# State-space sequence generation, then a tower with autocorrelation and low-rank expert projections

A Trainium2 kernel in raw Bass, and a series of changes to it. Each change is traced through the code, then its result is given.

`tables` loads the parameters and builds per-part factors, the operand scales and the router product `kq`. `generate` then runs 16 blocks of eight rows: the vector, Pool and scalar engines prepare factors and waves, the tensor engine multiplies them into `ps`, one PSUM bank per row, and the scalar engine copies `ps` to `kst`, which the sync queue stores by halves to DRAM. `tower` runs a software pipeline over 64 items, with steps numbered `2 * r + u` from -3, in which each step works on several items at once: normalisation, a folded DFT and its inverse, gathers at selected lags, and split-fp16 products for the base and low-rank projections. Counting semaphores between the engines and DMA queues order the hand-overs inside each phase, and `drain` separates dependent vector operations.

## The inputs

The reference program's inputs, by name, type and shape:

~~~text
x: float32 [64, 128, 64, 2]
L0_tok_log_dt: float32 [128, 2]
L0_tok_Lambda: float32 [64, 2]
L0_ffn_W_org: float32 [1024, 1024]
L0_ffn_lora_down: float32 [8, 1024, 64]
L0_ffn_lora_up: float32 [8, 64, 1024]
L0_ffn_lora_keys: float32 [8, 128]
L0_ffn_Wq: float32 [128, 1024]
~~~

## The kernel

This version passes the check below. Parts that the changes do not touch are left out, as marked.

~~~python
from contextlib import ExitStack
import numpy as np
import concourse.bass as bass
from concourse import mybir
F32 = mybir.dt.float32
F16 = mybir.dt.float16
U32 = mybir.dt.uint32
I32 = mybir.dt.int32
ALU = mybir.AluOpType
ACT = mybir.ActivationFunctionType
AX = mybir.AxisListType.X
P = 128
NT = 64
H = 128
N = 64
L = 1024
HALF = L // 2
PARTS = 4
PART = L // PARTS
E, R, KEY = 8, 64, 128
ER = E * R
IC = L // P
RC = ER // P
WH = IC // 2
Q = 256
M = 257
MS = 258
ROW = 2 * L
LN_EPS = 1e-5
REC_EPS = 1e-7
TOP = 2.0 ** 13
DOWN_TOP = 2.0 ** 9
ROUND = 12582912.0
TURN = 6.283185
SCORE = KEY ** -0.5
HB = 8
NB = H // HB
GATHERS = 5
GROW, SIGN, PHASE, SHIFT = range(4)
def split16(a):
    hi = a.astype(np.float16)
    return hi, (a - hi.astype(np.float64)).astype(np.float16)
def dft_constants():
    w = 2 * np.pi / L
    l0, l1 = np.arange(Q)[:, None], np.arange(1, Q + 1)[:, None]
    even, odd = 2 * np.arange(Q)[None] + 2, 2 * np.arange(Q)[None] + 1
    re_even = np.cos(w * (l0 * even % L)) - np.cos(w * (Q * even % L))
    re_odd = np.cos(w * (l0 * odd % L))
# ... lines 49 to 57 left out
def vit_tower(nc, wre, wim, log_dt, lam, w_org, down, up, keys, wq, fwd_c, inv_c, eye, out):
    with ExitStack() as ctx:
        def sb(name, shape, dt=F32):
            return ctx.enter_context(nc.sbuf_tensor(name, shape, dt))
        k_rows = nc.dram_tensor("k_rows", (NT * H, L), F32, kind="Internal").ap()
# ... lines 63 to 78 left out
        half_loaded = ctx.enter_context(nc.semaphore("half_loaded"))
# ... lines 80 to 82 left out
def tables(nc, v):
# ... lines 84 to 88 left out
    with ExitStack() as ctx:
        def sb(name, shape, dt=F32):
            return ctx.enter_context(nc.sbuf_tensor(name, shape, dt))
        def sem(name):
            return ctx.enter_context(nc.semaphore(name))
# ... lines 94 to 110 left out
        th = sb("th", [P, 2, H])
        ein = sb("ein", [P, PARTS, H])
        ex = sb("ex", [P, PARTS, H])
        ang = sb("ang", [P, 4 + 2 * PARTS, H])
        whole = sb("whole", [P, 4 + 2 * PARTS, H])
        sn = sb("sn", [P, 4 + 2 * PARTS, H])
        rot = sb("rot", [P, 2, PARTS, H])
        wk = [sb(f"wk{i}", [P, 2, H]) for i in range(6)]
        re, im = sb("re", [P, 2, H]), sb("im", [P, 2, H])
        q = [sb(f"q{i}", [P, H]) for i in range(10)]
        prod = sb("prod", [P, 4, PARTS, H])
        ps_kq = ctx.enter_context(nc.psum_tensor("ps_kq", [P, IC * E], F32))
        ps_sums = ctx.enter_context(nc.psum_tensor("ps_sums", [P, 3], F32))
        w_loaded, down_loaded, up_loaded = sem("w_loaded"), sem("down_loaded"), sem("up_loaded")
        const_loaded = sem("const_loaded")
        wq_loaded = sem("wq_loaded")
        kq_done = sem("kq_done")
        fills_ready = sem("fills_ready")
        sums_ready = sem("sums_ready")
        total_ready = sem("total_ready")
# ... lines 131 to 139 left out
        def _(sp):
            sp.dma_start(dt[:, 0, :], log_dt[0:1, :].partition_broadcast(P)).then_inc(small_loaded, 16)
            sp.dma_start(dt[:, 1, :], log_dt[1:2, :].partition_broadcast(P)).then_inc(small_loaded, 16)
            sp.dma_start(lamf[:, :], lam).then_inc(small_loaded, 16)
            sp.dma_start(wqf[:, :], wq).then_inc(wq_loaded, 16)
            sp.dma_start(keysf[:, :], keys).then_inc(wq_loaded, 16)
            sp.dma_start(wf[:, :, :], w_chunks).then_inc(w_loaded, 16)
            sp.dma_start(df[:, :, :], down.rearrange("(c p) o -> p c o", p=P)).then_inc(down_loaded, 16)
            sp.dma_start(uf[:, :, :], up.rearrange("(c p) o -> p c o", p=P)).then_inc(up_loaded, 16)
            sp.dma_start(ident[:, :], v["eye"]).then_inc(const_loaded, 16)
            sp.dma_start(fwd[:, :, :, :], v["fwd_c"]).then_inc(const_loaded, 16)
            sp.dma_start(inv[:, :, :, :], v["inv_c"]).then_inc(const_loaded, 16)
            sp.dma_start(half[:, :, :], w_chunks[:, 0:WH]).then_inc(half_loaded, 16)
            sp.wait_ge(const_loaded, 48)
        @block.tensor
        def _(pe):
            pe.wait_ge(wq_loaded, 32)
            for c in range(IC):
                last = nc.tensor.matmul(ps_kq[:, c * E:(c + 1) * E], wqf[:, c * P:(c + 1) * P], keysf[:, :],
                                        start=True, stop=True)
            last.then_inc(kq_done, 1)
            pe.wait_ge(fills_ready, 2)
            pe.wait_ge(sums_ready, 3)
            nc.tensor.matmul(ps_sums[:, :], ones[:, :], sums[:, :], start=True, stop=True).then_inc(total_ready, 1)
        @block.gpsimd
        def _(pool):
            nc.gpsimd.iota(pos[:, :], [[1, PART]], base=0, channel_multiplier=0,
                           allow_small_or_imprecise_dtypes=True).then_inc(pos_ready, 1)
            nc.gpsimd.memset(ones[:, :], 1.0).then_inc(fills_ready, 1)
            nc.gpsimd.memset(one_half[:, :], 0.5).then_inc(fills_ready, 1)
            pool.wait_ge(fills_ready, 2)
            pool.wait_ge(total_copied, 1)
            nc.gpsimd.tensor_tensor(root[:, :], total[:, :], one_half[:, :], ALU.pow).then_inc(root_ready, 1)
        @block.scalar
        def _(act):
            act.wait_ge(small_loaded, 48)
            nc.scalar.activation(dt[:, :, :], dt[:, :, :], ACT.Exp).then_inc(dt_ready, 1)
            act.wait_ge(args_ready, 1)
            nc.scalar.activation(th[:, :, :], tin[:, :, :], ACT.Tanh).then_inc(funcs_ready, 1)
            nc.scalar.activation(ex[:, :, :], ein[:, :, :], ACT.Exp).then_inc(funcs_ready, 1)
            nc.scalar.activation(sn[:, :, :], ang[:, :, :], ACT.Sin, scale=TURN).then_inc(funcs_ready, 1)
            act.wait_ge(kq_done, 1)
            nc.scalar.activation(kq[:, :, :], ps_kq[:, :].rearrange("p (c e) -> p c e", e=E), ACT.Copy)
            for k, (t, arrived) in enumerate(((wf, w_loaded), (df, down_loaded), (uf, up_loaded))):
                flat = t[:, :, :].rearrange("p a b -> p (a b)")
                act.wait_ge(arrived, 16)
                nc.scalar.activation(flat, flat, ACT.Square, accum_out=sums[:, k:k + 1]).then_inc(sums_ready, 1)
        @block.vector
        def _(dve):
            V = nc.vector
            def ts(out, in0, a, b=None, op0=ALU.mult, op1=ALU.bypass):
                return V.tensor_scalar(out, in0, a, b, op0, op1)
            V.memset(side[:, :], 0.0)
            dve.drain()
            V.memset(side[0:N, PHASE:PHASE + 1], 0.25)
            dve.wait_ge(small_loaded, 48)
            ts(side[:, GROW:GROW + 1], lamf[:, 0:1], 0.0, None, ALU.is_gt)
            dve.drain()
            ts(side[:, SIGN:SIGN + 1], side[:, GROW:GROW + 1], -2.0, 1.0, ALU.mult, ALU.add)
            for a in range(PARTS):
                ts(side[:, SHIFT + a:SHIFT + a + 1], side[:, GROW:GROW + 1], -float(L - PART), float(PART * a),
                   ALU.mult, ALU.add)
            dve.wait_ge(pos_ready, 1)
            ts(power[:, 0:1], side[:, GROW:GROW + 1], -float(PART - 1))
            dve.drain()
            ts(pos[:, :], pos[:, :], power[:, 0:1], None, ALU.add)
# ... lines 206 to 208 left out
            dve.drain()
            ts(zneg[:, :, :], z[:, :, :], side[:, SIGN:SIGN + 1])
            V.tensor_copy(zr[:, :], z[:, 0])
            ts(turns[:, :], z[:, 1], 1.0 / (2 * np.pi))
            dve.drain()
            for k, times in enumerate((1, L)):
                ts(tin[:, k], zneg[:, 0], 0.5 * times)
                ts(ang[:, 2 * k], zneg[:, 1], times / (4 * np.pi))
                ts(ang[:, 2 * k + 1], zneg[:, 1], times / (4 * np.pi), 0.25, ALU.mult, ALU.add)
            for a in range(PARTS):
                f = side[:, SHIFT + a:SHIFT + a + 1]
                ts(ein[:, a], z[:, 0], f)
                ts(ang[:, 4 + 2 * a], turns[:, :], f)
# ... lines 222 to 245 left out
            dve.drain()
            V.scalar_tensor_tensor(q[2][:, :], re[:, 1], lr, q[0][:, :], ALU.mult, ALU.subtract)
            V.scalar_tensor_tensor(q[3][:, :], re[:, 1], li, q[1][:, :], ALU.mult, ALU.add)
            dve.drain()
# ... lines 250 to 258 left out
            V.reciprocal(q[1][:, :], q[0][:, :])
            V.tensor_tensor(q[2][:, :], q[6][:, :], q[7][:, :], ALU.add)
            V.tensor_tensor(q[3][:, :], q[8][:, :], q[9][:, :], ALU.subtract)
            dve.drain()
            V.tensor_tensor(q[4][:, :], q[2][:, :], q[1][:, :], ALU.mult)
            V.tensor_tensor(q[5][:, :], q[3][:, :], q[1][:, :], ALU.mult)
            V.tensor_tensor(rot[:, 0], ex[:, :, :], sn[:, 5:4 + 2 * PARTS:2], ALU.mult)
            V.tensor_tensor(rot[:, 1], ex[:, :, :], sn[:, 4:4 + 2 * PARTS:2], ALU.mult)
            dve.drain()
            for k, (part, turn) in enumerate(((4, 0), (5, 1), (4, 1), (5, 0))):
                V.tensor_tensor(prod[:, k], q[part][:, :].unsqueeze(1).broadcast_to([P, PARTS, H]), rot[:, turn], ALU.mult)
            dve.drain()
            low, upp = slice(0, N), slice(N, P)
            V.tensor_tensor(s1[low], prod[low, 0], prod[low, 1], ALU.subtract)
            V.tensor_tensor(s2[upp], prod[upp, 1], prod[upp, 0], ALU.subtract)
            V.scalar_tensor_tensor(s1[upp], prod[upp, 2], -1.0, prod[upp, 3], ALU.mult, ALU.subtract)
            V.scalar_tensor_tensor(s2[low], prod[low, 2], -1.0, prod[low, 3], ALU.mult, ALU.subtract)
            dve.wait_ge(total_ready, 1)
            ts(total[:, :], ps_sums[:, :], 2.0 ** -80, None, ALU.max).then_inc(total_copied, 1)
            dve.wait_ge(root_ready, 1)
            V.tensor_scalar(power[:, :].bitcast(I32), root[:, :].bitcast(I32), 0x7F800000, None, ALU.bitwise_and)
            dve.drain()
            V.reciprocal(limit[:, 0:3], power[:, :])
            dve.drain()
            ts(scale[:, 1:2], limit[:, 1:2], DOWN_TOP)
            ts(limit[:, 3:4], limit[:, 0:1], TOP)
            dve.drain()
            V.scalar_tensor_tensor(scale[:, 2:3], limit[:, 2:3], TOP, scale[:, 1:2], ALU.mult, ALU.mult)
            dve.drain()
            V.tensor_tensor(scale[:, 0:1], limit[:, 3:4], scale[:, 2:3], ALU.min)
            dve.drain()
            V.scalar_tensor_tensor(scale[:, 2:3], scale[:, 0:1], 1.0 / DOWN_TOP, power[:, 1:2], ALU.mult, ALU.mult)
            V.reciprocal(scale[:, 3:4], scale[:, 0:1])
def generate(nc, v):
    zr, turns, s1, s2, pos, side = (v[k] for k in ("zr", "turns", "s1", "s2", "pos", "side"))
    wre, wim, by_half = v["wre"], v["wim"], v["by_half"]
    w16, scale, half, half_loaded = v["w16"], v["scale"], v["half"], v["half_loaded"]
    HG = HB // 2
    with ExitStack() as ctx:
        def sb(name, shape, dt=F32):
            return ctx.enter_context(nc.sbuf_tensor(name, shape, dt))
        def sem(name):
            return ctx.enter_context(nc.semaphore(name))
        wa = sb("wa", [P, 2, HB, N])
        wb = sb("wb", [P, 2, HB, N])
        pr = sb("pr", [P, HB, 2, 2, N])
# ... lines 305 to 312 left out
        ps = ctx.enter_context(nc.psum_tensor("ps_k", [P, HB, HALF], F32))
# ... lines 314 to 327 left out
        def blocks(eng, body):
            body(0, 0)
            body(0, 1)
            with eng.Fori(1, NB // 2) as r:
                body(r, 0)
                body(r, 1)
        def has(r, u, off):
            return not isinstance(r, int) or 2 * r + u + off >= 0
        def upto(eng, sm, r, u, off, per=1, short=0):
            if isinstance(r, int):
                if 2 * r + u + off >= 0:
                    eng.wait_ge(sm, per * (2 * r + u + off + 1) - short)
            else:
                eng.wait_ge(sm, r * (2 * per) + per * (u + off + 1) - short)
        def rows_of(r, u):
            b = (2 * r + u) * HB if isinstance(r, int) else r * (2 * HB) + u * HB
            return bass.ds(b, HB)
        def factor(t, r, u, a):
            return t[:, a, rows_of(r, u)].unsqueeze(2).broadcast_to([P, HB, N])
        @block.sync
        def _(sp):
            def load_next(r, u):
                static = isinstance(r, int)
                h2 = (2 * r + u + 2) * HB if static else sp.snap(r * (2 * HB) + (u + 2) * HB)
                need = 2 * r + u + 1 if static else sp.snap(r * 2 + (u + 1))
                for w_s, src in ((wa, wre), (wb, wim)):
                    sp.wait_ge(wp_ready, need)
                    sp.dma_start(w_s[:, u], src[:, bass.ds(h2, HB), :]).then_inc(w_loaded[u], 16)
            def store(r, u, off):
                def number(per, add):
                    add += (u + off) * per
                    return 2 * r * per + add if isinstance(r, int) else sp.snap(r * (2 * per) + add)
                rows = [number(HB, g * HG) for g in range(2)]
                need = [number(HB, (g + 1) * HG) for g in range(2)]
                for g in range(2):
                    for a in range(2):
                        sp.wait_ge(copied, need[g])
                        sp.dma_start(by_half[a, :, bass.ds(rows[g], HG), :],
                                     kst[a * N:(a + 1) * N, g]).then_inc(stored[g], 16)
            for u in range(2):
                for w_s, src in ((wa, wre), (wb, wim)):
                    sp.dma_start(w_s[:, u], src[:, u * HB:(u + 1) * HB, :]).then_inc(w_loaded[u], 16)
            for u in range(2):
                load_next(0, u)
            with sp.Fori(1, NB // 2 - 1) as r:
                for u in range(2):
                    load_next(r, u)
                    store(r, u, -2)
            for b in range(NB - 4, NB):
                store(b // 2, b % 2, 0)
            for g in range(2):
                sp.wait_ge(stored[g], 32 * NB)
        @block.gpsimd
        def _(pool):
            def body(r, u):
                upto(pool, wp_ready, r, u, -1)
                pool.wait_ge(w_loaded[u], 32 * (r + 1) if isinstance(r, int) else r * 32 + 32)
                for a in range(PARTS):
                    nc.gpsimd.tensor_tensor(pr[:, :, a % 2, a // 2], wb[:, u], factor(s2, r, u, a), ALU.mult)\
                        .then_inc(pr_ready, 1)
                upto(pool, whole_ready, r, u, 0)
                nc.gpsimd.tensor_tensor(ang[:, u], ang[:, u], whole[:, :, :], ALU.subtract).then_inc(part_ready, 1)
            blocks(pool, body)
        @block.scalar
        def _(act):
            def copies(r, u, off):
                for j in range(HB):
                    upto(act, k_done, r, u, off, 2, 1 - j // HG)
                    if j % HG == 0:
                        upto(act, stored[j // HG], r, u, off - 1, 32)
                    nc.scalar.activation(kst[:, j // HG, j % HG], ps[:, j], ACT.Copy).then_inc(copied, 1)
            def body(r, u):
                upto(act, par_ready, r, u, 0)
                upto(act, wave_ready, r, u, -2)
                for j in range(HB):
                    last = nc.scalar.activation(amp[:, u, j], pos[:, :], ACT.Exp, scale=zrb[:, u, j:j + 1])
                last.then_inc(exp_done, 1)
                if has(r, u, -2):
                    copies(r, u, -2)
                upto(act, part_ready, r, u, 0)
                nc.scalar.activation(ang[:, u], ang[:, u], ACT.Sin, scale=TURN).then_inc(sin_done, 1)
            blocks(act, body)
            copies(NB // 2, 0, -2)
            act.wait_ge(half_loaded, 16)
            for c in range(WH):
                nc.scalar.activation(w16[:, 0, c], half[:, c], ACT.Copy, scale=scale[:, 0:1]).then_inc(w_hi, 1)
            copies(NB // 2, 0, -1)
        @block.vector
        def _(dve):
            V = nc.vector
            def angles(r, u):
                upto(dve, exp_done, r, u, -2)
                V.tensor_copy(zrb[:, u], zr[:, rows_of(r, u)])
                V.tensor_copy(tub[:, u], turns[:, rows_of(r, u)])
                dve.drain().then_inc(par_ready, 1)
                for j in range(HB):
                    V.tensor_scalar(ang[:, u, j], pos[:, :], tub[:, u, j:j + 1], side[:, PHASE:PHASE + 1],
                                    ALU.mult, ALU.add)
                dve.drain()
                upto(dve, part_ready, r, u, -1)
                V.tensor_scalar(whole[:, :, :], ang[:, u], ROUND, -ROUND, ALU.add, ALU.add).then_inc(whole_ready, 1)
            def wave(r, u, off):
                w = (u + off) % 2
                upto(dve, k_done, r, u, off - 2, 2)
                upto(dve, exp_done, r, u, off)
                upto(dve, sin_done, r, u, off)
                V.tensor_tensor(wav[:, w], amp[:, w], ang[:, w], ALU.mult).then_inc(wave_ready, 1)
            def stationary(r, u):
                dve.wait_ge(w_loaded[u], 32 * (r + 1) if isinstance(r, int) else r * 32 + 32)
                upto(dve, k_done, r, u, -2, 2)
                for a in range(PARTS):
                    V.tensor_tensor(wp[:, u, :, a % 2, a // 2], wa[:, u], factor(s1, r, u, a), ALU.mult)
                dve.drain()
                upto(dve, pr_ready, r, u, 0, PARTS)
                V.tensor_tensor(wp[:, u], wp[:, u], pr[:, :], ALU.add).then_inc(wp_ready, 1)
            def body(r, u):
                angles(r, u)
                if has(r, u, -1):
                    wave(r, u, -1)
                stationary(r, u)
            blocks(dve, body)
            wave(NB // 2, 0, -1)
            for c in range(WH):
                dve.wait_ge(w_hi, c + 1)
                V.scalar_tensor_tensor(w16[:, 1, c], half[:, c], scale[:, 0:1], w16[:, 0, c], ALU.mult, ALU.subtract)
        @block.tensor
        def _(pe):
            def body(r, u):
                upto(pe, wp_ready, r, u, 0)
                upto(pe, wave_ready, r, u, 0)
                for j in range(HB):
                    if j % HG == 0:
                        upto(pe, copied, r, u, -1, HB, HB - HG - j)
                    for q in range(2):
                        last = nc.tensor.matmul(ps[:, j, q * PART:(q + 1) * PART],
                                                wp[:, u, j, q].rearrange("p a c -> p (a c)"), wav[:, u, j],
                                                start=True, stop=True)
                    if j % HG == HG - 1:
                        last.then_inc(k_done, 1)
            blocks(pe, body)
def tower(nc, v):
    ident, w16, d16, kq, fwd, inv, scale = (v[k] for k in ("ident", "w16", "d16", "kq", "fwd", "inv", "scale"))
    k_rows, out_rows, down, up = v["k_rows"], v["out_rows"], v["down"], v["up"]
    half, half_loaded = v["half"], v["half_loaded"]
    w_chunks = v["w_org"].rearrange("(c p) o -> p c o", p=P)
    twice = [nc.dram_tensor(f"k_twice{u}", (H * ROW, 1), F32, kind="Internal").ap() for u in range(2)]
    copies = [t.rearrange("(h w n) o -> w h (n o)", h=H, w=2) for t in twice]
    with ExitStack() as ctx:
        def sb(name, shape, dt=F32):
            return ctx.enter_context(nc.sbuf_tensor(name, shape, dt))
        def sem(name):
            return ctx.enter_context(nc.semaphore(name))
# ... lines 480 to 529 left out
        tr = ctx.enter_context(nc.psum_tensor("tr", [P, 2, 512], F32))
        fe = ctx.enter_context(nc.psum_tensor("fe", [P, 2, 512], F32))
        acc = ctx.enter_context(nc.psum_tensor("acc", [P, 2, 512], F32))
        hps = ctx.enter_context(nc.psum_tensor("hps", [P, 512], F32))
        mean = ctx.enter_context(nc.psum_tensor("mean", [P, E], F32))
# ... lines 535 to 547 left out
        S = {n: sem(n) for n in names}
# ... lines 549 to 551 left out
        FIRST, LOOP = -3, (1, 30)
        def steps(eng, step, first=FIRST):
            for i in range(first, 2 * LOOP[0]):
                step(i // 2, i % 2)
            with eng.Fori(LOOP[0], LOOP[1]) as r:
                step(r, 0)
                step(r, 1)
            for i in range(2 * LOOP[1], NT + 1):
                step(i // 2, i % 2)
        def at(r, u, i):
            return isinstance(r, int) and 2 * r + u == i
        def has(r, u, off):
            return not isinstance(r, int) or 0 <= 2 * r + u + off < NT
        def upto(eng, name, r, u, off, per=1):
            sm = S[name]
            if isinstance(r, int):
                if 2 * r + u + off >= 0:
                    eng.wait_ge(sm, per * (2 * r + u + off + 1))
            else:
                eng.wait_ge(sm, r * (2 * per) + per * (u + off + 1))
        def dma_upto(eng, sems, r, u, off, per=16):
            p, k = (u + off) % 2, (u + off) // 2
            if isinstance(r, int):
                if r + k >= 0:
                    eng.wait_ge(sems[p], per * (r + k + 1))
            else:
                eng.wait_ge(sems[p], r * per + per * (k + 1))
        @block.sync
        def _(sp):
            def number(r, mult, add):
                return mult * r + add if isinstance(r, int) else sp.snap(r * mult + add)
            def step(r, u):
                t4, t3, t2, tm = ((u + o) % 2 for o in (4, 3, 2, -1))
                row4, row2, rowm = (number(r, 2 * H, (u + o) * H) for o in (4, 2, -1))
                xn_need = number(r, 2, u + 3)
                out_need = number(r, 2, u)
                dbl_need = number(r, 32, 32 * ((u + 2) // 2 + 1))
                gone_need = number(r, 2, u + 2)
                if has(r, u, 4):
                    if not isinstance(r, int) or 2 * r + u + 2 >= 0:
                        sp.wait_ge(S["xn_ready"], xn_need)
                        sp.wait_ge(doubled[t4], dbl_need)
                    sp.dma_start(kt[:, t4], k_rows[bass.ds(row4, H), :]).then_inc(k_loaded[t4], 16)
                if has(r, u, -1):
                    sp.wait_ge(S["out_ready"], out_need)
                    sp.dma_start(out_rows[bass.ds(rowm, H), :], x2[:, tm]).then_inc(out_stored[tm], 16)
                if has(r, u, 2):
                    if has(r, u, 1):
                        sp.wait_ge(S["acc0_done"], gone_need)
                    sp.dma_start(kb[:, :], k_rows[bass.ds(row2, H), :]).then_inc(base_loaded[t2], 16)
                if has(r, u, 3):
                    for copy in range(2):
                        if has(r, u, 1):
                            sp.wait_ge(S["x2_ready"], gone_need)
                        else:
                            sp.wait_ge(k_loaded[t3], 16 * ((2 * r + u + 3) // 2 + 1))
                        sp.dma_start(copies[t3][copy], kt[:, t3]).then_inc(doubled[t3], 16)
            sp.dma_start(kt[:, 0], k_rows[0:H, :]).then_inc(k_loaded[0], 16)
            sp.dma_start(down_st, down.rearrange("(c p) o -> p c o", p=P)).then_inc(down_loaded, 16)
            step(-2, 1)
            sp.dma_start(half[:, :, :], w_chunks[:, WH:IC]).then_inc(half_loaded, 16)
            step(-1, 0)
            sp.wait_ge(w_lo, 1)
            sp.dma_start(half[:, :, :], up.rearrange("(c p) o -> p c o", p=P)).then_inc(half_loaded, 16)
            steps(sp, step, FIRST + 2)
            for u in range(2):
                sp.wait_ge(out_stored[u], 16 * NT // 2)
                sp.wait_ge(doubled[u], 32 * NT // 2)
        @block.gpsimd
        def _(pool):
            G = nc.gpsimd
            G.memset(mean_of[:, :], 1.0 / H).then_inc(const_ready, 1)
            G.memset(mhalf[:, :], -0.5).then_inc(const_ready, 1)
            G.iota(rowbase[:, :], [[0, 1]], base=0, channel_multiplier=ROW).then_inc(const_ready, 1)
            pool.wait_ge(const_ready, 3)
            def step(r, u):
                if has(r, u, 1):
                    if at(r, u, -1):
                        pool.wait_ge(down_lo, 1)
                    dma_upto(pool, doubled, r, u, 1, 32)
                    upto(pool, "x2_ready", r, u, 0)
                    upto(pool, "vals_ready", r, u, 1)
                    G.tensor_tensor(idx[:, :], lag[:, :], rowbase[:, :].broadcast_to([P, GATHERS]), ALU.add)
                    pool.drain()
                    for s in range(GATHERS):
                        G.indirect_dma_start(gb[:, s], None, twice[(u + 1) % 2],
                                             bass.IndirectOffsetOnAxis(ap=idx[:, s:s + 1], axis=0)).then_inc(gathered[s], 16)
                if has(r, u, 3):
                    a = (u + 3) % 2
                    upto(pool, "stats1", r, u, 3)
                    G.tensor_tensor(n1[:, a, 0:1], c1[:, a, 0:1], mhalf[:, :], ALU.pow).then_inc(S["rstd1"], 1)
                    upto(pool, "rstd1", r, u, 3)
                    G.tensor_tensor(n1[:, a, 1:2], c1[:, a, 1:2], n1[:, a, 0:1], ALU.mult).then_inc(S["norm1"], 1)
                if has(r, u, 3):
                    upto(pool, "xn_ready", r, u, 3)
                    G.tensor_tensor(odd[:, 1:HALF], xn[:, 1:HALF], xn[:, L - 1:HALF:-1], ALU.subtract)\
                        .then_inc(S["fold_odd1"], 1)
                if has(r, u, 2):
                    upto(pool, "t2_done", r, u, 1)
                    upto(pool, "sq_done", r, u, 2)
                    G.tensor_tensor(pw[:, :], sq[:, 0], sq[:, 1], ALU.add).then_inc(S["p_ready"], 1)
                if has(r, u, 3):
                    upto(pool, "fold_odd1", r, u, 3)
                    upto(pool, "t1_done", r, u, 1)
                    lo, hi = odd[:, 1:Q + 1], odd[:, HALF - 1:Q - 1:-1]
                    G.tensor_tensor(fo[:, a, 2], lo, hi, ALU.subtract).then_inc(S["fold_odd"], 1)
                    G.tensor_tensor(fo[:, a, 3], lo, hi, ALU.add).then_inc(S["fold_odd"], 1)
                if has(r, u, 1):
                    upto(pool, "stats2", r, u, 1)
                    G.tensor_tensor(n2[:, 0:1], c2[:, 0:1], mhalf[:, :], ALU.pow).then_inc(S["rstd2"], 1)
                    upto(pool, "rstd2", r, u, 1)
                    G.tensor_tensor(n2[:, 1:2], c2[:, 1:2], n2[:, 0:1], ALU.mult).then_inc(S["norm2"], 1)
            steps(pool, step)
        @block.scalar
        def _(act):
            A = nc.scalar.activation
            def step(r, u):
# ... lines 669 to 671 left out
                if has(r, u, 2):
                    upto(act, "f_done", r, u, 1)
                    upto(act, "t1_done", r, u, 2)
                    A(foT[:, 0].rearrange("p c h -> p (c h)"), tr[:, :, :].rearrange("p a b -> p (a b)"), ACT.Copy)\
                        .then_inc(S["foT_hi"], 1)
                if has(r, u, 0):
                    upto(act, "smax_done", r, u, 0)
                    A(ex8[:, :], mean[:, :], ACT.Exp, scale=SCORE, bias=soft[:, 1:2],
                      accum_out=soft[:, 2:3]).then_inc(S["sexp_done"], 1)
                if has(r, u, 1):
# ... lines 682 to 684 left out
                    dma_upto(act, out_stored, r, u, -1)
                    A(x2[:, t], kb[:, :], ACT.Identity, scale=wf[:, t, 6:7], bias=wf[:, t, 7:8])\
                        .then_inc(S["acc0_done"], 1)
                if has(r, u, 3):
                    a = (u + 3) % 2
                    upto(act, "norm1", r, u, 3)
                    upto(act, "fold_even", r, u, 2)
                    upto(act, "fold_odd1", r, u, 2)
                    A(xn[:, :], kt[:, a], ACT.Identity, scale=n1[:, a, 0:1], bias=n1[:, a, 1:2]).then_inc(S["xn_ready"], 1)
                if at(r, u, -2):
                    act.wait_ge(down_loaded, 16)
                    A(d16[:, 0], down_st, ACT.Copy, scale=scale[:, 1:2]).then_inc(down_hi, 1)
                if at(r, u, -2):
                    act.wait_ge(half_loaded, 32)
                    A(w16[:, 0, WH:IC], half[:, :, :], ACT.Copy, scale=scale[:, 0:1]).then_inc(w_hi, 1)
                if at(r, u, -1):
                    act.wait_ge(half_loaded, 48)
                    A(u16[:, 0], half[:, :, :], ACT.Copy, scale=scale[:, 2:3]).then_inc(up_hi, 1)
                if has(r, u, 2):
                    upto(act, "p_ready", r, u, 1)
                    upto(act, "f_done", r, u, 2)
                    A(sq[:, :, :], fe[:, :, :], ACT.Square, scale=1.0 / 32).then_inc(S["sq_done"], 1)
                if has(r, u, 0):
                    upto(act, "acc_done", r, u, -1)
                    upto(act, "h_tr", r, u, 0)
                    A(hT[:, 0].rearrange("p c h -> p (c h)"), tr[:, 1], ACT.Copy).then_inc(S["hT_hi"], 1)
                if has(r, u, 2):
                    upto(act, "i_done", r, u, 1)
                    upto(act, "t2_done", r, u, 2)
                    A(pT[:, 0].rearrange("p c h -> p (c h)"), tr[:, 0], ACT.Copy).then_inc(S["pT_hi"], 1)
                if has(r, u, 1):
                    upto(act, "norm2", r, u, 1)
                    upto(act, "t3_done", r, u, 0)
                    t = (u + 1) % 2
                    A(x2n[:, :], x2[:, t], ACT.Identity, scale=n2[:, 0:1], bias=n2[:, 1:2]).then_inc(S["x2n_ready"], 1)
                if has(r, u, 2):
                    upto(act, "corr_done", r, u, 1)
                    upto(act, "i_done", r, u, 2)
                    A(osb[:, :], fe[:, 1, 0:M], ACT.Copy).then_inc(S["o_copied"], 1)
                if has(r, u, 1):
                    t = (u + 1) % 2
                    upto(act, "base_done", r, u, -1)
                    upto(act, "t3_done", r, u, 1)
                    A(xT[:, t, 0].rearrange("p c h -> p (c h)"), tr[:, :, :].rearrange("p a b -> p (a b)"), ACT.Copy)\
                        .then_inc(S["xT_hi"], 1)
            steps(act, step)
        @block.vector
        def _(dve):
            V = nc.vector
            def ts(out, in0, a, b=None, op0=ALU.mult, op1=ALU.bypass):
                return V.tensor_scalar(out, in0, a, b, op0, op1)
            stt = V.scalar_tensor_tensor
            LOW_PARTS_AT = 4
            dve.wait_ge(const_ready, 3)
            def stats(src, st_, mv_, c_, name):
                V.bn_stats(st_[:, 0:6], src[:, 0:512])
                V.bn_stats(st_[:, 6:12], src[:, 512:1024])
                dve.drain()
                V.bn_aggr(mv_[:, :], st_[:, :])
                dve.drain()
                ts(c_[:, 0:1], mv_[:, 1:2], LN_EPS, None, ALU.add)
                ts(c_[:, 1:2], mv_[:, 0:1], -1.0)
                dve.drain().then_inc(S[name], 1)
            def low_parts(r, u):
                if has(r, u, 0):
                    upto(dve, "hT_hi", r, u, 0)
                    V.tensor_tensor(hT[:, 1].rearrange("p c h -> p (c h)"), tr[:, 1],
                                    hT[:, 0].rearrange("p c h -> p (c h)"), ALU.subtract).then_inc(S["hT_lo"], 1)
                if has(r, u, 2):
                    upto(dve, "pT_hi", r, u, 2)
                    V.tensor_tensor(pT[:, 1].rearrange("p c h -> p (c h)"), tr[:, 0],
                                    pT[:, 0].rearrange("p c h -> p (c h)"), ALU.subtract).then_inc(S["pT_lo"], 1)
            def step(r, u):
                if has(r, u, -1):
                    upto(dve, "acc_done", r, u, -1)
# ... lines 760 to 793 left out
                if has(r, u, 2):
                    upto(dve, "foT_hi", r, u, 2)
                    V.tensor_tensor(foT[:, 1].rearrange("p c h -> p (c h)"), tr[:, :, :].rearrange("p a b -> p (a b)"),
                                    foT[:, 0].rearrange("p c h -> p (c h)"), ALU.subtract).then_inc(S["foT_lo"], 1)
                if at(r, u, -2):
                    dve.wait_ge(down_hi, 1)
                    stt(d16[:, 1], down_st, scale[:, 1:2], d16[:, 0], ALU.mult, ALU.subtract).then_inc(down_lo, 1)
                    dve.wait_ge(w_hi, 1)
                    stt(w16[:, 1, WH:IC], half[:, :, :], scale[:, 0:1], w16[:, 0, WH:IC], ALU.mult, ALU.subtract)\
# ... lines 803 to 854 left out
                if has(r, u, 1):
                    t = (u + 1) % 2
                    upto(dve, "xT_hi", r, u, 1)
                    V.tensor_tensor(xT[:, t, 1].rearrange("p c h -> p (c h)"), tr[:, :, :].rearrange("p a b -> p (a b)"),
                                    xT[:, t, 0].rearrange("p c h -> p (c h)"), ALU.subtract).then_inc(S["xT_lo"], 1)
                if has(r, u, 2):
                    dve.drain()
# ... lines 862 to 878 left out
        def _(pe):
            mm = nc.tensor.matmul
            PASSES = ((0, 0), (0, 1), (1, 0))
            def down_product(x):
                for c in range(IC):
                    for a, b in PASSES:
                        first, last = c == 0 and (a, b) == (0, 0), c == IC - 1 and a == 1
                        m = mm(hps[:, :], x[:, a, c], d16[:, b, c], start=first, stop=last)
                return m
            def base(x, chunks):
                for c in chunks:
                    for a, b in PASSES:
                        for o in range(2):
                            m = mm(acc[:, o], x[:, a, c], w16[:, b, c, o * 512:(o + 1) * 512],
                                   start=c == 0 and (a, b) == (0, 0), stop=False, skip_group_check=True)
                return m
            def lora_up(chunks):
                for c in chunks:
                    for a, b in PASSES:
                        for o in range(2):
                            m = mm(acc[:, o], hT[:, a, c], u16[:, b, c, o * 512:(o + 1) * 512],
                                   start=False, stop=c == RC - 1 and a == 1, skip_group_check=True)
                return m
            def forward():
                for part in range(4):
                    for c in range(2):
                        for a, b in PASSES:
                            m = mm(fe[:, part // 2, (part % 2) * Q:(part % 2 + 1) * Q], foT[:, a, 2 * part + c],
                                   fwd[:, b, 2 * part + c], start=c == 0 and (a, b) == (0, 0), stop=c == 1 and a == 1)
                return m
            def backward():
                for part in range(2):
                    for c in range(2):
                        for a, b in PASSES:
                            m = mm(fe[:, part, 0:MS], pT[:, a, 2 * part + c], inv[:, b, 2 * part + c],
                                   start=c == 0 and (a, b) == (0, 0), stop=c == 1 and a == 1)
                return m
            def transposes(dst, src, count):
                for c in range(count):
                    m = nc.tensor.transpose(dst[:, c * P:(c + 1) * P], src[:, c * P:(c + 1) * P], ident[:, :])
                return m
            tr_flat = tr[:, :, :].rearrange("p a b -> p (a b)")
            pe.wait_ge(const_ready, 3)
            def step(r, u):
                x = xT[:, u]
                if at(r, u, 0):
                    pe.wait_ge(down_lo, 1)
                    pe.wait_ge(w_lo, 1)
                if has(r, u, 0):
                    upto(pe, "xT_lo", r, u, 0)
                    upto(pe, "hs_ready", r, u, -1)
                    down_product(x).then_inc(S["down_done"], 1)
                if has(r, u, 2):
                    a = (u + 2) % 2
                    upto(pe, "fold_odd", r, u, 2, 2)
                    upto(pe, "even_folded", r, u, 2)
                    upto(pe, "xsum_ready", r, u, 0)
                    transposes(tr_flat, fo[:, a].rearrange("p a b -> p (a b)"), 8).then_inc(S["t1_done"], 1)
                if has(r, u, 0):
                    upto(pe, "sc_ready", r, u, 0)
                    mm(mean[:, :], mean_of[:, :], sc[:, :], start=True, stop=True).then_inc(S["mean_done"], 1)
                    upto(pe, "out_ready", r, u, -1)
                    base(x, range(0, 3))
                if has(r, u, 2):
                    upto(pe, "foT_lo", r, u, 2)
                    upto(pe, "corr_done", r, u, 1)
                    forward().then_inc(S["f_done"], 1)
                if has(r, u, 0):
                    base(x, range(3, 5))
                    upto(pe, "hs_ready", r, u, 0)
                    if has(r, u, 2):
                        upto(pe, "foT_lo", r, u, 2)
                    transposes(tr[:, 1], hs[:, :], RC).then_inc(S["h_tr"], 1)
                if has(r, u, 2):
                    upto(pe, "p_ready", r, u, 2)
                    transposes(tr[:, 0], pw[:, :], 4).then_inc(S["t2_done"], 1)
                if has(r, u, 0):
                    base(x, range(5, IC)).then_inc(S["base_done"], 1)
                if has(r, u, 2):
                    upto(pe, "pT_lo", r, u, 2)
                    upto(pe, "sq_done", r, u, 2)
                    backward().then_inc(S["i_done"], 1)
                if has(r, u, 0):
                    upto(pe, "hT_lo", r, u, 0)
                    if at(r, u, 0):
                        pe.wait_ge(up_lo, 1)
                    lora_up(range(0, RC // 2))
                if has(r, u, 1):
                    upto(pe, "x2n_ready", r, u, 1)
                    if has(r, u, 2):
                        upto(pe, "pT_lo", r, u, 2)
                    if has(r, u, 0):
                        upto(pe, "hT_lo", r, u, 0)
                    transposes(tr_flat, x2n[:, :], 8).then_inc(S["t3_done"], 1)
                if has(r, u, 0):
                    lora_up(range(RC // 2, RC)).then_inc(S["acc_done"], 1)
            steps(pe, step)
def kernel(**inputs):
# ... lines 977 to 993 left out
    args = [nc.dram_tensor(f"in_{k}", a.shape, mybir.dt.from_np(a.dtype), kind="ExternalInput").ap()
            for k, a in arrays.items()]
    out = nc.dram_tensor("out", (NT, H, L), F32, kind="ExternalOutput").ap()
# ... lines 997 to 1000 left out
~~~

## The check

Each version is built for the chip and then run in the instruction-level simulator with its race detector on. The run must end, and the outputs must be finite and agree with the reference within bounds. A version can fail by a data race (a PSUM bank conflict among them), a semaphore race, a deadlock, NaN or inf, wrong values, a read of memory that it has not written, or a refusal by the build. The simulator fills memory that was never written with NaN and refuses most reads of bytes that still belong to an earlier tile.

## Change 1, to the kernel above

This one passes the check and is taken as given; a later change starts from it.

~~~diff
--- before.py
+++ after.py
@@ -358,7 +358,7 @@
                     add += (u + off) * per
                     return 2 * r * per + add if isinstance(r, int) else sp.snap(r * (2 * per) + add)
                 rows = [number(HB, g * HG) for g in range(2)]
-                need = [number(HB, (g + 1) * HG) for g in range(2)]
+                need = [number(2, g + 1) for g in range(2)]
                 for g in range(2):
                     for a in range(2):
                         sp.wait_ge(copied, need[g])
@@ -391,11 +391,10 @@
         @block.scalar
         def _(act):
             def copies(r, u, off):
-                for j in range(HB):
-                    upto(act, k_done, r, u, off, 2, 1 - j // HG)
-                    if j % HG == 0:
-                        upto(act, stored[j // HG], r, u, off - 1, 32)
-                    nc.scalar.activation(kst[:, j // HG, j % HG], ps[:, j], ACT.Copy).then_inc(copied, 1)
+                for g in range(2):
+                    upto(act, k_done, r, u, off, 2, 1 - g)
+                    upto(act, stored[g], r, u, off - 1, 32)
+                    nc.scalar.activation(kst[:, g], ps[:, g * HG:(g + 1) * HG], ACT.Copy).then_inc(copied, 1)
             def body(r, u):
                 upto(act, par_ready, r, u, 0)
                 upto(act, wave_ready, r, u, -2)
@@ -457,7 +456,7 @@
                 upto(pe, wave_ready, r, u, 0)
                 for j in range(HB):
                     if j % HG == 0:
-                        upto(pe, copied, r, u, -1, HB, HB - HG - j)
+                        upto(pe, copied, r, u, -1, 2, 1 - j // HG)
                     for q in range(2):
                         last = nc.tensor.matmul(ps[:, j, q * PART:(q + 1) * PART],
                                                 wp[:, u, j, q].rearrange("p a c -> p (a c)"), wav[:, u, j],
@@ -694,16 +693,16 @@
                 if at(r, u, -2):
                     act.wait_ge(down_loaded, 16)
                     A(d16[:, 0], down_st, ACT.Copy, scale=scale[:, 1:2]).then_inc(down_hi, 1)
+                if has(r, u, 2):
+                    upto(act, "p_ready", r, u, 1)
+                    upto(act, "f_done", r, u, 2)
+                    A(sq[:, :, :], fe[:, :, :], ACT.Square, scale=1.0 / 32).then_inc(S["sq_done"], 1)
                 if at(r, u, -2):
                     act.wait_ge(half_loaded, 32)
                     A(w16[:, 0, WH:IC], half[:, :, :], ACT.Copy, scale=scale[:, 0:1]).then_inc(w_hi, 1)
                 if at(r, u, -1):
                     act.wait_ge(half_loaded, 48)
                     A(u16[:, 0], half[:, :, :], ACT.Copy, scale=scale[:, 2:3]).then_inc(up_hi, 1)
-                if has(r, u, 2):
-                    upto(act, "p_ready", r, u, 1)
-                    upto(act, "f_done", r, u, 2)
-                    A(sq[:, :, :], fe[:, :, :], ACT.Square, scale=1.0 / 32).then_inc(S["sq_done"], 1)
                 if has(r, u, 0):
                     upto(act, "acc_done", r, u, -1)
                     upto(act, "h_tr", r, u, 0)
~~~

## Change 2, on top of change 1

~~~diff
--- before.py
+++ after.py
@@ -690,19 +690,19 @@
                     upto(act, "fold_even", r, u, 2)
                     upto(act, "fold_odd1", r, u, 2)
                     A(xn[:, :], kt[:, a], ACT.Identity, scale=n1[:, a, 0:1], bias=n1[:, a, 1:2]).then_inc(S["xn_ready"], 1)
-                if at(r, u, -2):
+                if at(r, u, -3):
                     act.wait_ge(down_loaded, 16)
                     A(d16[:, 0], down_st, ACT.Copy, scale=scale[:, 1:2]).then_inc(down_hi, 1)
-                if has(r, u, 2):
-                    upto(act, "p_ready", r, u, 1)
-                    upto(act, "f_done", r, u, 2)
-                    A(sq[:, :, :], fe[:, :, :], ACT.Square, scale=1.0 / 32).then_inc(S["sq_done"], 1)
                 if at(r, u, -2):
                     act.wait_ge(half_loaded, 32)
                     A(w16[:, 0, WH:IC], half[:, :, :], ACT.Copy, scale=scale[:, 0:1]).then_inc(w_hi, 1)
                 if at(r, u, -1):
                     act.wait_ge(half_loaded, 48)
                     A(u16[:, 0], half[:, :, :], ACT.Copy, scale=scale[:, 2:3]).then_inc(up_hi, 1)
+                if has(r, u, 2):
+                    upto(act, "p_ready", r, u, 1)
+                    upto(act, "f_done", r, u, 2)
+                    A(sq[:, :, :], fe[:, :, :], ACT.Square, scale=1.0 / 32).then_inc(S["sq_done"], 1)
                 if has(r, u, 0):
                     upto(act, "acc_done", r, u, -1)
                     upto(act, "h_tr", r, u, 0)
~~~

The change runs the scalar engine's `d16` activation one step earlier, at step -3, and puts the `sq` activation back behind the `w16` and `u16` ones. Two things are to be checked: whether `down_st` is loaded and its bytes are free of other use from step -3 until its last read, and whether the waits before `w16`, `u16` and `sq` can all be met in this order.

The load of `down_st` is the second DMA on `sp`, with no wait before it, so `act.wait_ge(down_loaded, 16)` at step -3 (`2 * r + u`) is met. The last read is the vector engine's `stt` into `d16[:, 1]` at step -2, behind `down_hi`. It raises `down_lo`, which Pool takes before its first gathers at step -1. Load and last read stand where they stood in the version it starts from; the scalar read only moves earlier between them, so the bytes are held no longer.

At step -2 `w16` needs `half_loaded` at 32: 16 from `tables` and 16 from the DMA after `step(-2, 1)`, whose waits are all on `k_loaded[0]` at 16. `w_lo` needs `foT_hi`, `down_hi` and `w_hi`, all ahead of `sq` on the scalar queue. It releases the DMA that lifts `half_loaded` to 48 for `u16`. `sq` then waits for `f_done` at 1, fed by `foT_lo`, which stands above the `w_hi` wait. At step -1 `p_ready` at 1 follows `sq_done` at 1, and `w16` and `u16` precede `sq`. Apart from `d16`, this is the scalar engine's order in the kernel above, which passes, so no wait closes a circle.

Verdict: it passes the check.

Result: the version passed the check.

## Change 3, to the kernel above

~~~diff
--- before.py
+++ after.py
@@ -358,7 +358,7 @@
                     add += (u + off) * per
                     return 2 * r * per + add if isinstance(r, int) else sp.snap(r * (2 * per) + add)
                 rows = [number(HB, g * HG) for g in range(2)]
-                need = [number(HB, (g + 1) * HG) for g in range(2)]
+                need = [number(2, g + 1) for g in range(2)]
                 for g in range(2):
                     for a in range(2):
                         sp.wait_ge(copied, need[g])
~~~

The change makes `store` in `generate` compute its thresholds on `copied` at two per block instead of `HB` per block, and leaves the copies and the other waits as they are. Two things are to be checked: whether `copied` reaching `need[g]` means that all `HG` rows of `kst[:, g]` for that block are written, and whether the waits on `stored` still keep `kst` from being overwritten before its store has read it.

The scalar engine copies one row per activation, `kst[:, j // HG, j % HG]`, and each adds 1 to `copied`, so a block adds `HB` = 8. Half 0 of block b is complete at 8b+4 and half 1 at 8b+8. `number(2, g + 1)` asks for 2b+g+1. The first store is block 0, at r = 1, u = 0 with `off` = -2: `need[0]` is 1, and 1 means only that row j = 0 is written. The DMA then reads `kst[a * N:(a + 1) * N, g]`, all four rows, while the copy of row 1 may still be running or unissued. The `wp_ready` waits on the same queue do not cover the copies. Block 1 is further off, with 3 asked where 12 is needed.

In the other direction, the copies wait for `stored[j // HG]` at 32b, and each half takes two stores of 16 per block. The store's read of `kst` is unordered against the copies writing it, so stale rows can reach `by_half`.

Verdict: it fails with a data race.

Result: the version failed with a data race.

~~~text
RaceCondition: Single-core race (core 0)
READ(kst) without proper synchronization with prior op WRITE(kst) which is Activation instruction #36, but this READ is only synchronized with Activation instructions through #35. The current op is SDMA packets on HWDGE queue of SP (qSPDynamicHW) engines 0,1,2,3,4,5,6,7,8,9,10,11,12,13,14,15 (#22 on engine 0).
Prior Instruction I-533 : ACT Activation wait:S[k_done]>=R[Activation_tmp_523] out=[dt.float32@kst_set+512:[[4096, 128], [1, 512]]] in=[dt.float32@ps_k_set+512:[[4096, 128], [1, 512]], 0, 1, 0] func=ActivationFunctionType.Copy  update:S[copied]++1
[cut]
~~~

## Change 4, to the kernel above

~~~diff
--- before.py
+++ after.py
@@ -36,7 +36,7 @@
 HB = 8
 NB = H // HB
 GATHERS = 5
-GROW, SIGN, PHASE, SHIFT = range(4)
+GROW, SIGN, LOWER, UPPER, NLOWER, PHASE, SHIFT = range(7)
 def split16(a):
     hi = a.astype(np.float16)
     return hi, (a - hi.astype(np.float64)).astype(np.float16)
@@ -118,7 +118,6 @@
         wk = [sb(f"wk{i}", [P, 2, H]) for i in range(6)]
         re, im = sb("re", [P, 2, H]), sb("im", [P, 2, H])
         q = [sb(f"q{i}", [P, H]) for i in range(10)]
-        prod = sb("prod", [P, 4, PARTS, H])
         ps_kq = ctx.enter_context(nc.psum_tensor("ps_kq", [P, IC * E], F32))
         ps_sums = ctx.enter_context(nc.psum_tensor("ps_sums", [P, 3], F32))
         w_loaded, down_loaded, up_loaded = sem("w_loaded"), sem("down_loaded"), sem("up_loaded")
@@ -191,6 +190,9 @@
                 return V.tensor_scalar(out, in0, a, b, op0, op1)
             V.memset(side[:, :], 0.0)
             dve.drain()
+            V.memset(side[0:N, LOWER:LOWER + 1], 1.0)
+            V.memset(side[N:P, UPPER:UPPER + 1], 1.0)
+            V.memset(side[0:N, NLOWER:NLOWER + 1], -1.0)
             V.memset(side[0:N, PHASE:PHASE + 1], 0.25)
             dve.wait_ge(small_loaded, 48)
             ts(side[:, GROW:GROW + 1], lamf[:, 0:1], 0.0, None, ALU.is_gt)
@@ -265,14 +267,21 @@
             V.tensor_tensor(rot[:, 0], ex[:, :, :], sn[:, 5:4 + 2 * PARTS:2], ALU.mult)
             V.tensor_tensor(rot[:, 1], ex[:, :, :], sn[:, 4:4 + 2 * PARTS:2], ALU.mult)
             dve.drain()
-            for k, (part, turn) in enumerate(((4, 0), (5, 1), (4, 1), (5, 0))):
-                V.tensor_tensor(prod[:, k], q[part][:, :].unsqueeze(1).broadcast_to([P, PARTS, H]), rot[:, turn], ALU.mult)
-            dve.drain()
-            low, upp = slice(0, N), slice(N, P)
-            V.tensor_tensor(s1[low], prod[low, 0], prod[low, 1], ALU.subtract)
-            V.tensor_tensor(s2[upp], prod[upp, 1], prod[upp, 0], ALU.subtract)
-            V.scalar_tensor_tensor(s1[upp], prod[upp, 2], -1.0, prod[upp, 3], ALU.mult, ALU.subtract)
-            V.scalar_tensor_tensor(s2[low], prod[low, 2], -1.0, prod[low, 3], ALU.mult, ALU.subtract)
+            for a in range(PARTS):
+                V.tensor_tensor(q[6][:, :], q[4][:, :], rot[:, 0, a], ALU.mult)
+                V.tensor_tensor(q[7][:, :], q[5][:, :], rot[:, 1, a], ALU.mult)
+                V.tensor_tensor(q[8][:, :], q[4][:, :], rot[:, 1, a], ALU.mult)
+                V.tensor_tensor(q[9][:, :], q[5][:, :], rot[:, 0, a], ALU.mult)
+                dve.drain()
+                V.tensor_tensor(q[0][:, :], q[6][:, :], q[7][:, :], ALU.subtract)
+                V.tensor_tensor(q[1][:, :], q[8][:, :], q[9][:, :], ALU.add)
+                dve.drain()
+                ts(q[2][:, :], q[1][:, :], side[:, UPPER:UPPER + 1])
+                ts(q[3][:, :], q[0][:, :], side[:, UPPER:UPPER + 1])
+                dve.drain()
+                V.scalar_tensor_tensor(s1[:, a], q[0][:, :], side[:, LOWER:LOWER + 1], q[2][:, :], ALU.mult, ALU.subtract)
+                V.scalar_tensor_tensor(s2[:, a], q[1][:, :], side[:, NLOWER:NLOWER + 1], q[3][:, :], ALU.mult, ALU.subtract)
+                dve.drain()
             dve.wait_ge(total_ready, 1)
             ts(total[:, :], ps_sums[:, :], 2.0 ** -80, None, ALU.max).then_inc(total_copied, 1)
             dve.wait_ge(root_ready, 1)
@@ -607,8 +616,8 @@
                             sp.wait_ge(k_loaded[t3], 16 * ((2 * r + u + 3) // 2 + 1))
                         sp.dma_start(copies[t3][copy], kt[:, t3]).then_inc(doubled[t3], 16)
             sp.dma_start(kt[:, 0], k_rows[0:H, :]).then_inc(k_loaded[0], 16)
+            step(-2, 1)
             sp.dma_start(down_st, down.rearrange("(c p) o -> p c o", p=P)).then_inc(down_loaded, 16)
-            step(-2, 1)
             sp.dma_start(half[:, :, :], w_chunks[:, WH:IC]).then_inc(half_loaded, 16)
             step(-1, 0)
             sp.wait_ge(w_lo, 1)
@@ -646,16 +655,15 @@
                     upto(pool, "xn_ready", r, u, 3)
                     G.tensor_tensor(odd[:, 1:HALF], xn[:, 1:HALF], xn[:, L - 1:HALF:-1], ALU.subtract)\
                         .then_inc(S["fold_odd1"], 1)
-                if has(r, u, 2):
-                    upto(pool, "t2_done", r, u, 1)
-                    upto(pool, "sq_done", r, u, 2)
-                    G.tensor_tensor(pw[:, :], sq[:, 0], sq[:, 1], ALU.add).then_inc(S["p_ready"], 1)
-                if has(r, u, 3):
                     upto(pool, "fold_odd1", r, u, 3)
                     upto(pool, "t1_done", r, u, 1)
                     lo, hi = odd[:, 1:Q + 1], odd[:, HALF - 1:Q - 1:-1]
                     G.tensor_tensor(fo[:, a, 2], lo, hi, ALU.subtract).then_inc(S["fold_odd"], 1)
                     G.tensor_tensor(fo[:, a, 3], lo, hi, ALU.add).then_inc(S["fold_odd"], 1)
+                if has(r, u, 2):
+                    upto(pool, "t2_done", r, u, 1)
+                    upto(pool, "sq_done", r, u, 2)
+                    G.tensor_tensor(pw[:, :], sq[:, 0], sq[:, 1], ALU.add).then_inc(S["p_ready"], 1)
                 if has(r, u, 1):
                     upto(pool, "stats2", r, u, 1)
                     G.tensor_tensor(n2[:, 0:1], c2[:, 0:1], mhalf[:, :], ALU.pow).then_inc(S["rstd2"], 1)
@@ -691,7 +699,7 @@
                     upto(act, "fold_even", r, u, 2)
                     upto(act, "fold_odd1", r, u, 2)
                     A(xn[:, :], kt[:, a], ACT.Identity, scale=n1[:, a, 0:1], bias=n1[:, a, 1:2]).then_inc(S["xn_ready"], 1)
-                if at(r, u, -2):
+                if at(r, u, -3):
                     act.wait_ge(down_loaded, 16)
                     A(d16[:, 0], down_st, ACT.Copy, scale=scale[:, 1:2]).then_inc(down_hi, 1)
                 if at(r, u, -2):
~~~

The change builds `s1` and `s2` part by part with mask columns in `side` instead of `prod`, and reorders the `down_st` load, the `d16` activation and the Pool's `p_ready` and `fold_odd` work. Two things are to be checked: whether the masked forms give the old `s1` and `s2` on both partition halves, and whether the new order in `tower` leaves no circular wait and no buffer overwritten early.

On partitions 0-63 `side` holds `LOWER` = 1, `NLOWER` = -1 and `UPPER` = 0; on 64-127 they are 0, 0 and 1. Per part, `q[0]` is q4·rot0 − q5·rot1 and `q[1]` is q4·rot1 + q5·rot0. The low half gets s1 = q0 − 0 and s2 = −q1 − 0; the high half gets s1 = 0 − q1 and s2 = 0 − q0. These equal the four `prod` expressions. The loop never writes `q[4]` or `q[5]`, and a drain parts each write from its readers.

The `down_st` load now follows `step(-2, 1)`, whose waits are all on `k_loaded[0]`, filled by `sp` itself, so `d16` at step -3 can start. The last read still raises `down_lo` before Pool's first gathers. At step i Pool's `p_ready` now stands behind the `t1_done` wait for block i+1. Its own `t2_done` wait names that block too, and the Trainium skill (TensorE: Matmul & The Clock Gate) has matmuls complete in program order, so t1 is finished by then. `fo`, `pw` and `sq` are still rewritten behind `t1_done`, `t2_done` and `p_ready`.

Verdict: it passes the check.

Result: the version passed the check.
